# A change to a kernel

A Trainium2 kernel in Tile. Each change is traced through the code before it is run; then its result is given, and at the end why.

## The kernel

This version passes the check below. Lines that stand in the diff are not repeated here, as marked.

~~~python
from contextlib import ExitStack
import concourse.bass as bass
import concourse.tile as tile
from concourse import mybir
from concourse.masks import make_identity
from concourse._compat import with_exitstack
F32 = mybir.dt.float32
FR = mybir.dt.float32r
AF = mybir.ActivationFunctionType
ALU = mybir.AluOpType
ET = mybir.EngineType
AX = mybir.AxisListType
PSUM = bass.MemoryType.PSUM
X_A11, X_A12, X_A22, X_S1, X_S2, X_S3, X_S4 = range(7)
W_B11, W_B22, W_B21, W_T1, W_T2, W_T3, W_T4 = range(7)
PROD = {
    1: (X_A11, W_B11),
    2: (X_A12, W_B21),
    3: (X_S4, W_B22),
    4: (X_A22, W_T4),
    5: (X_S1, W_T1),
    6: (X_S2, W_T2),
    7: (X_S3, W_T3),
}
@with_exitstack
def kernel_body(
    ctx: ExitStack,
    tc: tile.TileContext,
    x: bass.AP,
    cx: bass.AP,
    Wq: bass.AP,
    bq: bass.AP,
    Wk: bass.AP,
    bk: bass.AP,
    Wv: bass.AP,
    bv: bass.AP,
    w_router: bass.AP,
    w_gating: bass.AP,
    w_gate: bass.AP,
    w_up: bass.AP,
    w_down: bass.AP,
    out: bass.AP,
):
    nc = tc.nc
    P = 128
    B, TQ, D = x.shape
    TK = cx.shape[1]
    E, _, FF = w_gate.shape
    KC = D // P
    NJ = FF // (2 * P)
    NT = B * TQ
    KT = 125
    NK = TK // KT
    G = 4
    GT = G * TQ
    NH = 2
    HT = NT // NH
    HB = B // NH
    N = HT // 2
    NTT = HT // P
    SCALE = 1.0 / 16.0
    EPS = 1e-5
# ... lines 63 to 78 stand in the diff
        n = 1
        for s in shape[1:]:
            n *= s
        v = t[: shape[0], :n]
# ... lines 83 to 89 stand in the diff
    make_identity(nc, ident)
    nhalf = cpool.tile([P, G], F32, name="nhalf")
# ... lines 92 to 129 stand in the diff
        nc.scalar.dma_start(wn[:, 0], Wq.rearrange("(c p) d -> p c d", p=P))
        nc.sync.dma_start(wn[:, 1], Wk.rearrange("(c p) d -> p c d", p=P))
        row(b_b[:, 0], bq)
# ... lines 133 to 144 stand in the diff
        for s in range(2):
            for j in range(KC):
                ps = psa([P, D], f"ps_w{s}{j}")
                for i in range(KC):
                    nc.tensor.transpose(
                        ps[:, i * P : (i + 1) * P], wn[:, s, i, j * P : (j + 1) * P], ident
                    )
                nc.scalar.copy(wT[:, s, j, :], ps)
    def join_weights():
        for i in range(KC):
            ps = psa([P, D], f"ps_m{i}")
            for j in range(KC):
                nc.tensor.matmul(
                    ps, wT[:, 0, j, i * P : (i + 1) * P], wT[:, 1, j, :],
                    start=(j == 0), stop=(j == KC - 1),
# ... lines 160 to 166 stand in the diff
                op0=ALU.mult, op1=ALU.add, accum_out=r_sb[:, i : i + 1],
            )
        nc.vector.tensor_tensor_reduce(
            out=junk, in0=b_b[:, 1], in1=b_b[:, 0], scale=1.0, scalar=0.0,
            op0=ALU.mult, op1=ALU.add, accum_out=bqk_b,
        )
    def join_key_bias():
        ps = psa([P, D], "ps_vb")
        for j in range(KC):
            nc.tensor.matmul(
                ps, bkb[:, j, :], wT[:, 0, j, :], start=(j == 0), stop=(j == KC - 1)
            )
        nc.vector.tensor_copy(v_b, ps)
    qkT = {}
    cs = {}
    def attn_group(g):
        xt = xg[g]
        st = spool.tile([TQ, G, nc.vector.BN_STATS_DIM], F32, tag="st4", name=f"sta{g}", bufs=2)
        mv = spool.tile([TQ, G, nc.vector.BN_AGGR_DIM], F32, tag="mv4", name=f"mva{g}", bufs=2)
# ... lines 186 to 219 stand in the diff
                    ps, m_sb[:, k, m * P : (m + 1) * P], xnT[:, k, :],
                    start=(k == 0), stop=(k == KC - 1),
                )
# ... lines 223 to 286 stand in the diff
                nc.tensor.matmul(
# ... lines 288 to 306 stand in the diff
        t0 = b * TQ
        while t0 < (b + 1) * TQ:
            tt, p0 = divmod(t0, P)
            n = min(P - p0, (b + 1) * TQ - t0)
            nc.sync.dma_start(acc[tt][p0 : p0 + n, :], x1[t0 - b * TQ : t0 - b * TQ + n, :])
            t0 += n
        st = spool.tile([TQ, nc.vector.BN_STATS_DIM], F32, tag="st1", name=f"stb{b}")
        mv = spool.tile([TQ, nc.vector.BN_AGGR_DIM], F32, tag="mv1", name=f"mvb{b}")
        nc.vector.bn_stats(st, x1)
        nc.vector.bn_aggr(mv, st)
# ... lines 317 to 375 stand in the diff
        nc.vector.reduce_sum(ps_, pr, axis=AX.X)
        nc.vector.tensor_scalar_add(ps_, ps_, 1e-9)
        nc.vector.reciprocal(ps_, ps_)
# ... lines 379 to 445 stand in the diff
        opening = t // 2 not in bk_
        if opening:
            gather(t // 2)
            bk_[t // 2] = psum(f"D{t // 2}", f"pd{h}_{e}_{t // 2}")
# ... lines 450 to 456 stand in the diff
            done.setdefault(t // 2, []).append((h, e, t, pd))
    def gather(bank, aside=False):
        if len(done.get(bank, ())) < min(2, NTT - 2 * bank):
            return
        for h, e, t, pd in done.pop(bank):
# ... lines 462 to 468 stand in the diff
                nc.vector.scalar_tensor_tensor(
                    acc[tt], pd, w, acc[tt], op0=ALU.mult, op1=ALU.add
                )
        if e == E - 1:
            t0 = (h * NTT + 2 * bank) * P
            a = accs[h, bank]
            nc.sync.dma_start(
# ... lines 476 to 485 stand in the diff
    def unwritten(d):
        n, _, _, fi, t = d[:5]
        halves = ((0,), (0, 1), (1,))[(t > 2) + (t > 3)]
        return n == newest[0] and any(f"hlo{T}{1 - fi}" in carry for T in halves)
    newest = [None]
    owed = [0]
    def fill(k, old_only=False):
        owed[0] += k
        while owed[0] and len(downs) > KEEP and not unwritten(downs[0]) and not (
            old_only and downs[0][0] == newest[0]
        ):
            down_group()
            owed[0] -= 1
# ... lines 499 to 508 stand in the diff
    def finish(*names):
        for name in names:
            if name in carry:
                carry.pop(name)()
    def parts(hid, blk):
        T, F = blk
        return [t[:, T * N : (T + 1) * N] for t in hid[F]]
    def keep_hidden(hid, blk):
        hi, lo = parts(hid, blk)
        s = sg[blk]
        nc.scalar.copy(hi, s)
        carry["hlo%d%d" % blk] = lambda: nc.vector.tensor_sub(lo, s, f(hi))
    def put_off(hid, blk, src):
        s = sg[blk]
        hi, lo = parts(hid, blk)
        carry["hf%d%d" % blk] = lambda: nc.vector.tensor_mul(s, s, src)
# ... lines 525 to 628 stand in the diff
        else:
            carry["silu01"] = lambda: silu(n, (0, 1), c12)
        if up:
            T_OF = (range(0, 3), range(4, NTT), range(3, 4))
            order = [(0, t) for t in T_OF[0]]
            order += [(1, t) for t in T_OF[1]]
            order += [(0, t) for t in T_OF[1]] + [(0, 3)]
            order += [(1, t) for t in T_OF[0]] + [(1, 3)]
            if n == len(steps) - 1:
                order.append(order.pop(order.index((0, NTT - 1))))
            seen = set()
# ... lines 640 to 679 stand in the diff
    nc.vector.tensor_copy(bkb, bk_c.unsqueeze(2).to_broadcast([P, KC, P]))
    join_biases()
    turn_weights()
    join_weights()
    go(groups[0], 2)
    batch(0, 2)
    go(groups[0], 2)
    join_key_bias()
    nc.scalar.copy(wv_hi, wv)
    nc.gpsimd.tensor_sub(wv_lo, wv, f(wv_hi))
    batch(1, 2)
    go(groups[0], 2)
    groups[1] = attn_group(1)
    go(groups[1], 3)
    batch(2, 2)
    batch(0)
# ... lines 696 to 805 stand in the diff
    "L0_ffn_w_down",
]
_OUTS = [((16, 112, 256), "float32")]
def kernel(**inputs):
    import numpy as _np
    import concourse.bacc as _bacc
    import concourse.tile as _tile
    from concourse import mybir as _mybir
    from concourse.bass_utils import run_bass_kernel_spmd as _run
    nc = _bacc.Bacc("TRN2", target_bir_lowering=False, num_devices=1)
    arrays, args = {}, []
    for name in _INS:
        a = _np.ascontiguousarray(inputs[name])
        arrays[f"in_{name}_dram"] = a
        args.append(
            nc.dram_tensor(
                f"in_{name}_dram", a.shape, _mybir.dt.from_np(a.dtype), kind="ExternalInput"
            ).ap()
        )
    for i, (shape, dtype) in enumerate(_OUTS):
        dt = _mybir.dt.from_np(_np.dtype(dtype))
        args.append(nc.dram_tensor(f"out_{i}_dram", shape, dt, kind="ExternalOutput").ap())
    with _tile.TileContext(nc) as tc:
        kernel_body(tc, *args)
    r = _run(nc, [arrays], core_ids=[0])
    got = tuple(r.results[0][f"out_{i}_dram"] for i in range(len(_OUTS)))
    return got[0]
~~~

## The check

Each version is built for the chip and then run in the instruction-level simulator with its race detector on. The run must end, and the outputs must be finite and agree with the reference within bounds. A version can fail by a data race, a semaphore race, a deadlock, NaN or inf, wrong values, a read of memory that it has not written, or a refusal by the build. The simulator fills memory that was never written with NaN and refuses most reads of bytes that still belong to an earlier tile. Tile gives a tile its slot at its first write; tiles of one tag take their slots in the order in which the code first writes them, while other ready work may be reordered; a deadlock over slots is found when the kernel is built. The race detector takes semaphore waits and drains, with what follows from them, as order. Queue order serves between TensorE's matmuls and transposes, except in the row-tile case below; on another engine it does not order a compute instruction's write after an earlier compute instruction's read, whatever the distance. It also counts as data races, when nothing orders them, two engines on one PSUM bank and 32-partition quadrant, reads included; two matmuls from different row tiles of one tiling mode into one bank and quadrant; and two Pool instructions in which different Q7 cores both read or both write the same 16 partitions, the cores being counted from each operand's start partition. A wait on an engine's compute instruction covers its earlier compute instructions. Most reads of SBUF or PSUM bytes last written under another tensor's name are refused, padding included.

## Change 1, to the kernel above

~~~diff
--- before.py
+++ after.py
@@ -63,16 +63,16 @@
     out_f = out.rearrange("b t d -> (b t) d")
     cpool = ctx.enter_context(tc.tile_pool(name="const", bufs=1))
     fpool = ctx.enter_context(tc.tile_pool(name="ffn", bufs=2))
-    apool = ctx.enter_context(tc.tile_pool(name="attn", bufs=2))
     spool = ctx.enter_context(tc.tile_pool(name="small", bufs=3))
     pspool = ctx.enter_context(tc.tile_pool(name="ps", bufs=1, space=PSUM))
+    ctx.enter_context(tc.manual_schedule(engines={ET.PE, ET.DVE, ET.Activation, ET.Pool}))
+    V, GP = nc.vector, nc.gpsimd
     PASSES = ((0, 0), (0, 1), (1, 0))
     def f(t):
         return t.bitcast(F32)
     def psum(tag, name):
         return pspool.tile([P, 512], F32, tag=tag, name=name)
-    TAGS_ALL = ["a", "A", "B", "C", "D0", "D1", "D2", "D3"]
-    tags = {"list": TAGS_ALL, "n": 0}
+    tags = {"list": ["A", "B", "C", "E", "D0", "D1", "D2", "D3"], "n": 0}
     def psa(shape, name):
         t = psum(tags["list"][tags["n"] % len(tags["list"])], name)
         tags["n"] += 1
@@ -83,7 +83,10 @@
         if len(shape) == 3:
             v = v.rearrange("p (a b) -> p a b", a=shape[1])
         return v
-    zero = fpool.tile([P, 256], F32, tag="y", name="zero", bufs=3)
+    BUFS = {"w": 8, "d": 4, "hhi": 4, "hlo": 4, "s": 11, "v1": 2, "raw": 3, "rawd": 2, "tt": 2, "y": 3}
+    def buf(tag, shape, name, dtype=F32):
+        return fpool.tile(shape, dtype, tag=tag, name=name, bufs=BUFS[tag])
+    zero = buf("y", [P, 256], "zero")
     nc.vector.memset(zero, 0.0)
     zero = zero.bitcast(mybir.dt.bfloat16)
     ident = cpool.tile([P, P], F32, name="ident")
@@ -92,38 +95,52 @@
     nc.vector.memset(nhalf, -0.5)
     warm = cpool.tile([P, G], F32, name="warm")
     nc.scalar.activation(warm, nhalf, AF.Exp)
-    xs_hi = [cpool.tile([P, N], FR, name=f"xs_hi{i}") for i in range(7)]
-    xs_lo = [cpool.tile([P, N], FR, name=f"xs_lo{i}") for i in range(7)]
-    x1T = cpool.tile([P, KC, HT], F32, name="x1T")
+    xs_hi = [[cpool.tile([P, N], FR, name=f"xs_hi{h}{i}") for i in range(7)] for h in range(NH)]
+    xs_lo = [[cpool.tile([P, N], FR, name=f"xs_lo{h}{i}") for i in range(7)] for h in range(NH)]
     pairs = [(h, b, min(2, NTT - 2 * b)) for h in range(NH) for b in range((NTT + 1) // 2)]
     accs = {(h, b): cpool.tile([P, n, D], F32, name=f"acc{h}{b}") for h, b, n in pairs}
     acc = [accs[h, b][:, i, :] for h, b, n in pairs for i in range(n)]
     cw = cpool.tile([P, NT // P, E], F32, name="cw")
-    wv_hi = cpool.tile([P, KC, D], FR, name="wv_hi")
-    wv_lo = cpool.tile([P, KC, D], FR, name="wv_lo")
-    m_sb = cpool.tile([P, KC, D], F32, name="m_sb")
     r_sb = cpool.tile([P, KC], F32, name="r_sb")
-    bv_b = cpool.tile([P, D], F32, name="bv_b")
-    v_b = cpool.tile([P, D], F32, name="v_b")
     bqk_b = cpool.tile([P, 1], F32, name="bqk_b")
     wr = cpool.tile([P, KC, 2 * E], F32, name="wr")
+    WF = 2 * 7 * P
+    wide = [buf("w", [P, WF], f"wide{i}") for i in range(7)]
+    qk_b = [wide[0][:, i * KC * GT : (i + 1) * KC * GT] for i in range(2)]
+    late = [wide[i] for i in (3, 1, 2)]
+    xg_b = [t[:TQ, : G * D] for t in late]
+    ctx_b = [t[:KT, G * D : G * D + NK * D] for t in late]
+    xnT_b = wide[4][:, : KC * GT]
+    x1_b = [wide[4][:TQ, KC * GT + i * D : KC * GT + (i + 1) * D] for i in range(3)]
+    x1T = [wide[5 + h].rearrange("p (k t) -> p k t", k=KC) for h in range(NH)]
+    wn = buf("d", [P, 2, KC, D], "wn")
+    wT = buf("d", [P, 2, KC, D], "wT")
+    wv_b = buf("d", [P, 2, KC, D], "wv_b", FR)
+    wv_hi, wv_lo = wv_b[:, 0], wv_b[:, 1]
+    mix = buf("d", [P, 4, D], "mix")
+    m_sb, bv_b, v_b = mix[:, :KC], mix[:, KC], mix[:, KC + 1]
+    b_b = buf("rawd", [P, 2, D], "b_b")
+    wv = buf("rawd", [P, KC, D], "wv")
+    bk_c = spool.tile([P, KC], F32, tag="bk_c", name="bk_c", bufs=1)
+    junk = cpool.tile([P, D], F32, name="junk")
+    bkb = buf("y", [P, D], "bkb").rearrange("p (k q) -> p k q", k=KC)
     xg = {}
     ctxs = {}
     def load_x(g):
-        t = apool.tile([TQ, G, D], F32, tag="xg", name=f"xg{g}", bufs=3)
+        t = xg_b[g % 3].rearrange("t (b d) -> t b d", b=G)
         nc.sync.dma_start(t, x[g * G : (g + 1) * G].rearrange("b t d -> t b d"))
         xg[g] = t
-    def load_ctx(b, pool=apool, tag="ctx", bufs=2):
-        t = pool.tile([KT, NK, D], F32, tag=tag, name=f"ctx{b}", bufs=bufs)
-        nc.sync.dma_start(t, cx[b].rearrange("(c p) d -> p c d", p=KT))
+    CB = 11
+    def load_ctx(b):
+        i = b % CB
+        if i < 8:
+            t = buf(("hhi", "hlo")[i % 2], [KT, NK, D], f"ctx{b}")
+        else:
+            t = ctx_b[i - 8].rearrange("p (c d) -> p c d", c=NK)
+        src = cx[b].rearrange("(p c) d -> p c d", c=NK)
+        nc.sync.dma_start(t[:TQ], src[:TQ])
+        nc.sync.dma_start(t[TQ:], src[TQ:])
         ctxs[b] = t
-    wn = fpool.tile([P, 2, KC, D], F32, tag="hhi", name="wn", bufs=4)
-    wT = fpool.tile([P, 2, KC, D], F32, tag="hlo", name="wT", bufs=4)
-    bk_c = spool.tile([P, KC], F32, tag="bk_c", name="bk_c", bufs=1)
-    b_b = fpool.tile([P, 2, D], F32, tag="dhi", name="b_b", bufs=2)
-    bkb = fpool.tile([P, D], F32, tag="y", name="bkb", bufs=3)
-    bkb = bkb.rearrange("p (k q) -> p k q", k=KC)
-    wv = fpool.tile([P, KC, D], F32, tag="rawd", name="wv", bufs=2)
     def load_weights():
         def row(t, v):
             nc.sync.dma_start(t, v.rearrange("(o d) -> o d", o=1).to_broadcast([P, D]))
@@ -133,12 +150,12 @@
         with nc.allow_non_contiguous_dma(reason="bias columns"):
             nc.sync.dma_start(bk_c, bk.rearrange("(c p) -> p c", p=P))
         row(b_b[:, 1], bk)
-        ctx_early(0)
-        ctx_early(1)
+        load_ctx(0)
+        load_ctx(1)
         row(bv_b, bv)
-        ctx_early(2)
+        load_ctx(2)
         nc.sync.dma_start(wv, Wv.rearrange("(c p) d -> p c d", p=P))
-        ctx_early(3)
+        load_ctx(3)
         nc.sync.dma_start(wr[:, :, :E], w_router.rearrange("(c p) e -> p c e", p=P))
         nc.sync.dma_start(wr[:, :, E:], w_gating.rearrange("(c p) e -> p c e", p=P))
     def turn_weights():
@@ -160,7 +177,6 @@
                 )
             nc.scalar.copy(m_sb[:, i, :], ps)
     def join_biases():
-        junk = apool.tile([P, D], F32, tag="junk", name="junkb", bufs=1)
         for i in range(KC):
             nc.vector.tensor_tensor_reduce(
                 out=junk, in0=wn[:, 1, i, :], in1=b_b[:, 0], scale=1.0, scalar=0.0,
@@ -186,34 +202,34 @@
         rs = spool.tile([TQ, G], F32, tag="rs4", name=f"rsa{g}", bufs=2)
         for i in range(G):
             if i % 2 == 0:
-                yield "rest", 1
+                yield
             nc.vector.bn_stats(st[:, i, :], xt[:, i, :])
             nc.vector.bn_aggr(mv[:, i, :], st[:, i, :])
         nc.vector.tensor_scalar_add(rs, mv[:, :, 1], EPS)
         nc.gpsimd.tensor_tensor(rs, rs, nhalf[:TQ, :G], op=ALU.pow)
-        xn = apool.tile([TQ, G, D], F32, tag="xn", name=f"xn{g}", bufs=1)
+        xn2 = [buf("tt", [TQ, 2, D], f"xn{g}_{i}") for i in range(2)]
+        xn = [xn2[i // 2][:, i % 2, :] for i in range(G)]
         for i in range(G):
             if i % 2 == 0:
-                yield "rest", 1
+                yield
             nc.vector.tensor_scalar(
-                xn[:, i, :], xt[:, i, :], mv[:, i, 0:1], rs[:, i : i + 1],
+                xn[i], xt[:, i, :], mv[:, i, 0:1], rs[:, i : i + 1],
                 op0=ALU.subtract, op1=ALU.mult,
             )
             nc.gpsimd.tensor_add(xt[:, i, :], xt[:, i, :], bv_b[:TQ])
-        xnT = apool.tile([P, KC, GT], F32, tag="xnT", name=f"xnT{g}", bufs=1)
+        xnT = xnT_b.rearrange("p (k t) -> p k t", k=KC)
         c = spool.tile([TQ, G], F32, tag="c", name=f"c{g}", bufs=2)
-        junk = apool.tile([TQ, D], F32, tag="junk", name=f"junk{g}", bufs=1)
         for k in range(KC):
-            yield "end", None
+            yield
             ps = psa([P, GT], f"ps_xT{g}_{k}")
             for i in range(G):
                 nc.tensor.transpose(
-                    ps[:, i * TQ : (i + 1) * TQ], xn[:, i, k * P : (k + 1) * P], ident[:TQ, :TQ]
+                    ps[:, i * TQ : (i + 1) * TQ], xn[i][:, k * P : (k + 1) * P], ident[:TQ, :TQ]
                 )
             nc.scalar.copy(xnT[:, k, :], ps)
-        qk = apool.tile([P, KC, GT], F32, tag="qkT", name=f"qkT{g}")
+        qk = qk_b[g % 2].rearrange("p (k t) -> p k t", k=KC)
         for m in range(KC):
-            yield "end", None
+            yield
             ps = psa([P, GT], f"ps_qk{g}_{m}")
             for k in range(KC):
                 nc.tensor.matmul(
@@ -223,64 +239,50 @@
             nc.scalar.activation(qk[:, m, :], ps, AF.Identity, bias=r_sb[:, m : m + 1])
             for i in range(2 * m, 2 * m + 2):
                 nc.vector.tensor_tensor_reduce(
-                    out=junk, in0=xn[:, i, :], in1=v_b[:TQ], scale=1.0, scalar=0.0,
+                    out=junk[:TQ], in0=xn[i], in1=v_b[:TQ], scale=1.0, scalar=0.0,
                     op0=ALU.mult, op1=ALU.add, accum_out=c[:, i : i + 1],
                 )
         nc.vector.tensor_scalar(c, c, bqk_b[:TQ], None, op0=ALU.add)
         cs[g] = c
         qkT[g] = qk
-    def attn_batch(b, spread):
+    def attn_batch(b):
         g, i = divmod(b, G)
         ct = ctxs[b]
-        if spread:
-            t = apool.tile([P, KC, TK], F32, tag="ctT", name=f"ctT{b}", bufs=1)
-            ctT = [t[:, k, :] for k in range(KC)]
-        else:
-            ctT = [tmp("s", f"ctT{b}_{k}", 11)[:, :TK] for k in range(KC)]
+        ctT = [buf("s", [P, TK], f"ctT{b}_{k}") for k in range(KC)]
         for k in range(KC):
-            yield (("end", 1), ("mid", 0))[k]
             ps = psa([P, TK], f"ps_cT{b}_{k}")
             for c in range(NK):
                 nc.tensor.transpose(
                     ps[:, c * KT : (c + 1) * KT], ct[:, c, k * P : (k + 1) * P], ident[:KT, :KT]
                 )
             nc.scalar.copy(ctT[k], ps)
-        yield "end", 0
-        while g not in qkT:
-            yield "end", 0
+            yield
         sc = psa([TQ, TK], f"ps_s{b}")
         for k in range(KC):
             nc.tensor.matmul(
                 sc, qkT[g][:, k, i * TQ : (i + 1) * TQ], ctT[k],
                 start=(k == 0), stop=(k == KC - 1),
             )
-        if spread:
-            yield "head", 1
         mx = spool.tile([TQ, 1], F32, tag="mx", name=f"mx{b}")
         nc.vector.reduce_max(mx, sc, axis=AX.X)
         cb = cs[g][:, i : i + 1]
         nc.vector.tensor_scalar(mx, mx, cb, None, op0=ALU.add)
         nb = spool.tile([TQ, 1], F32, tag="nb", name=f"nb{b}")
         nc.vector.tensor_scalar(nb, cb, mx, SCALE, op0=ALU.subtract, op1=ALU.mult)
-        yield "act", 1
-        p = apool.tile([TQ, TK], F32, tag="p", name=f"p{b}")
+        yield
+        p = buf("s", [TQ, TK], f"p{b}")
         l = spool.tile([TQ, 1], F32, tag="l", name=f"l{b}")
         nc.scalar.activation(p, sc, AF.Exp, bias=nb, scale=SCALE, accum_out=l)
-        if spread:
-            nc.scalar.activation(warm, nhalf, AF.Silu)
-        yield "end", 1
-        pT = apool.tile([KT, NK, TQ], F32, tag="pT", name=f"pT{b}")
+        yield
+        pT = buf("s", [KT, NK, TQ], f"pT{b}")
         ps = psa([KT, NK, TQ], f"ps_pT{b}")
         for c in range(NK):
             nc.tensor.transpose(ps[:, c, :], p[:, c * KT : (c + 1) * KT], ident[:TQ, :TQ])
-        if spread:
-            yield "act", 0
         nc.scalar.copy(pT, ps)
         rl = spool.tile([TQ, 1], F32, tag="rl", name=f"rl{b}")
         nc.vector.reciprocal(rl, l)
-        yield "mid", 0
-        aT_hi = apool.tile([P, KC, TQ], FR, tag="aT_hi", name=f"aTh{b}", bufs=1)
-        aT_lo = apool.tile([P, KC, TQ], FR, tag="aT_lo", name=f"aTl{b}", bufs=1)
+        yield
+        aT = buf("v1", [P, 2, KC, TQ], f"aT{b}", FR)
         ps = psa([P, KC, TQ], f"ps_aT{b}")
         for k in range(KC):
             for c in range(NK):
@@ -288,19 +290,17 @@
                     ps[:, k, :], ct[:, c, k * P : (k + 1) * P], pT[:, c, :],
                     start=(c == 0), stop=(c == NK - 1),
                 )
-        nc.scalar.copy(aT_hi, ps)
-        nc.vector.tensor_sub(aT_lo, ps, f(aT_hi))
-        yield "end", 1
+        nc.scalar.copy(aT[:, 0], ps)
+        nc.vector.tensor_sub(aT[:, 1], ps, f(aT[:, 0]))
+        yield
         po = psa([TQ, D], f"ps_o{b}")
         for k in range(KC):
             for s, (a, w) in enumerate(PASSES):
                 nc.tensor.matmul(
-                    po, (aT_hi, aT_lo)[a][:, k, :], (wv_hi, wv_lo)[w][:, k, :],
+                    po, aT[:, a, k, :], (wv_hi, wv_lo)[w][:, k, :],
                     start=(k == 0 and s == 0), stop=(k == KC - 1 and s == 2),
                 )
-        if spread or b >= HB:
-            yield "rest", 0
-        x1 = apool.tile([TQ, D], F32, tag="x1", name=f"x1_{b}", bufs=2)
+        x1 = x1_b[b % 3]
         nc.vector.scalar_tensor_tensor(
             x1, po, rl, xg[g][:, i, :], op0=ALU.mult, op1=ALU.add
         )
@@ -317,59 +317,63 @@
         rs = spool.tile([TQ, 1], F32, tag="rs1", name=f"rsb{b}")
         nc.vector.tensor_scalar_add(rs, mv[:, 1:2], EPS)
         nc.gpsimd.tensor_tensor(rs, rs, nhalf[:TQ, :1], op=ALU.pow)
-        yield "tail", 0
-        x1n = apool.tile([TQ, D], F32, tag="x1n", name=f"x1n{b}", bufs=2)
+        yield
+        x1n = buf("y", [TQ, D], f"x1n{b}")
         nc.vector.tensor_scalar(x1n, x1, mv[:, 0:1], rs, op0=ALU.subtract, op1=ALU.mult)
-        yield "mid", 1
+        yield
         ps = psa([P, KC, TQ], f"ps_x1T{b}")
         for k in range(KC):
             nc.tensor.transpose(ps[:, k, :], x1n[:, k * P : (k + 1) * P], ident[:TQ, :TQ])
-        cols = slice((b % HB) * TQ, (b % HB + 1) * TQ)
-        nc.scalar.copy(x1T[:, :, cols], ps)
-    def blocks_of_x(c0, c1):
-        return [x1T[:, k, s * N + c0 : s * N + c1] for s in range(2) for k in range(KC)]
-    def split_x(i, src, c0, c1, eng):
-        nc.scalar.copy(xs_hi[i][:, c0:c1], src)
-        eng.tensor_sub(xs_lo[i][:, c0:c1], src, f(xs_hi[i][:, c0:c1]))
-    def logits(ps, *tiles):
-        for j in tiles:
+        h, at = divmod(b, HB)
+        nc.scalar.copy(x1T[h][:, :, at * TQ : (at + 1) * TQ], ps)
+        yield
+    def blocks_of_x(h, c0, c1):
+        return [x1T[h][:, k, s * N + c0 : s * N + c1] for s in range(2) for k in range(KC)]
+    def split_x(h, i, src, c0, c1, eng):
+        nc.scalar.copy(xs_hi[h][i][:, c0:c1], src)
+        eng.tensor_sub(xs_lo[h][i][:, c0:c1], src, f(xs_hi[h][i][:, c0:c1]))
+    def sums(b, eng):
+        h = b // HB
+        c0 = (b % HB - HB // 2) * TQ
+        c1 = c0 + TQ
+        a11, a12, a21, a22 = blocks_of_x(h, c0, c1)
+        t = buf("s", [P, 4, TQ], f"sx{b}")
+        s1, s2, s3, s4 = (t[:, i, :] for i in range(4))
+        nc.vector.tensor_add(s1, a21, a22)
+        nc.vector.tensor_sub(s2, s1, a11)
+        split_x(h, X_S2, s2, c0, c1, eng)
+        nc.vector.tensor_sub(s3, a11, a21)
+        split_x(h, X_S1, s1, c0, c1, eng)
+        nc.vector.tensor_sub(s4, a12, s2)
+        split_x(h, X_S3, s3, c0, c1, eng)
+        split_x(h, X_A22, a22, c0, c1, eng)
+        split_x(h, X_S4, s4, c0, c1, eng)
+    def route(h):
+        ps = psa([P, NTT, 2 * E], f"ps_lg{h}")
+        for j in range(NTT):
             for k in range(KC):
                 nc.tensor.matmul(
-                    ps[:, j, :], x1T[:, k, j * P : (j + 1) * P], wr[:, k, :],
+                    ps[:, j, :], x1T[h][:, k, j * P : (j + 1) * P], wr[:, k, :],
                     start=(k == 0), stop=(k == KC - 1),
                 )
-    def route(h):
-        if h == 0:
-            ps = psum("D3", "ps_lg0")[:, : NTT * 2 * E].rearrange("p (j s) -> p j s", j=NTT)
-            logits(ps, *range(0, 2))
-            yield
-            logits(ps, *range(2, 3))
-            yield "act", 0
-            logits(ps, *range(3, 5))
-            yield "end", 0
-            logits(ps, *range(5, NTT))
-        else:
-            yield "mid", 1
-            ps = psa([P, NTT, 2 * E], "ps_lg1")
-            logits(ps, *range(0, 4))
-            yield "end", 1
-            logits(ps, *range(4, NTT))
+            if j == 3:
+                yield
         lg = spool.tile([P, NTT, 2, E], F32, tag="lg", name=f"lg{h}", bufs=1)
         nc.scalar.copy(lg, ps.rearrange("p j (s e) -> p j s e", s=2))
-        yield "rest", 1
         mx = spool.tile([P, NTT, 2], F32, tag="lmx", name=f"lmx{h}", bufs=1)
         nc.vector.reduce_max(mx, lg, axis=AX.X)
         nc.vector.tensor_sub(lg, lg, mx.unsqueeze(3).to_broadcast([P, NTT, 2, E]))
-        yield "act", 1
+        yield
         nc.scalar.activation(lg[:, :, 0, :], lg[:, :, 0, :], AF.Exp)
         nc.scalar.activation(lg[:, :, 1, :], lg[:, :, 1, :], AF.Exp, scale=10.0)
-        nc.scalar.activation(warm, nhalf, AF.Silu)
-        yield "rest", 1
+        if h == NH - 1:
+            nc.scalar.activation(warm, nhalf, AF.Silu)
+        yield
         sm = spool.tile([P, NTT, 2], F32, tag="lsm", name=f"lsm{h}", bufs=1)
         nc.vector.reduce_sum(sm, lg, axis=AX.X)
         nc.vector.reciprocal(sm, sm)
         nc.vector.tensor_mul(lg, lg, sm.unsqueeze(3).to_broadcast([P, NTT, 2, E]))
-        yield "rest", 1
+        yield
         pr = spool.tile([P, NTT, E], F32, tag="lpr", name=f"lpr{h}", bufs=1)
         nc.vector.tensor_mul(pr, lg[:, :, 0, :], lg[:, :, 1, :])
         ps_ = spool.tile([P, NTT], F32, tag="lps", name=f"lps{h}", bufs=1)
@@ -379,67 +383,84 @@
         nc.vector.tensor_mul(
             cw[:, h * NTT : (h + 1) * NTT, :], pr, ps_.unsqueeze(2).to_broadcast([P, NTT, E])
         )
-    steps = [(h, e, j, m) for h in range(NH) for e in range(E) for j in range(NJ) for m in range(2)]
+        yield
+    steps = [(e, h, j, m) for e in range(E) for h in range(NH) for j in range(NJ) for m in range(2)]
+    PER = 2 * NJ
+    NW = E * PER
     wts = {}
     wds = {}
     raws = {}
-    def load_raw(n):
-        if n >= len(steps) or n in raws:
-            return
-        h, e, j, m = steps[n]
-        src = (w_gate, w_up)[m]
+    rawds = {}
+    tts = {}
+    def load_raw(k):
+        e, i = divmod(k, PER)
+        j, m = divmod(i, 2)
         fs = slice(2 * j * P, (2 * j + 2) * P)
-        raw = fpool.tile([P, 4, P], F32, tag="raw", name=f"raw{n}", bufs=4)
+        raw = buf("raw", [P, 4, P], f"raw{k}")
         nc.sync.dma_start(
             raw.rearrange("p (k s) f -> p k (s f)", k=KC),
-            src[e, :, fs].rearrange("(k p) f -> p k f", p=P),
+            (w_gate, w_up)[m][e, :, fs].rearrange("(k p) f -> p k f", p=P),
         )
-        rd = None
-        if m == 1:
-            rd = fpool.tile([P, 2, D], F32, tag="rawd", name=f"rawd{n}", bufs=2)
-            nc.sync.dma_start(rd, w_down[e, fs, :].rearrange("(s p) d -> p s d", p=P))
-        raws[n] = (raw, rd)
-    def load_t(n):
-        if n >= len(steps):
-            return
-        load_raw(n)
-        raw = raws[n][0]
-        b12, b11, b22, b21 = (raw[:, i, :] for i in range(4))
-        tt = fpool.tile([P, 4, P], F32, tag="tt", name=f"tt{n}", bufs=2)
+        raws[k] = raw
+    def load_rawd(q):
+        e, j = divmod(q, NJ)
+        fs = slice(2 * j * P, (2 * j + 2) * P)
+        rawds[q] = buf("rawd", [P, 2, D], f"rawd{q}")
+        nc.sync.dma_start(rawds[q], w_down[e, fs, :].rearrange("(s p) d -> p s d", p=P))
+    def load_t(k):
+        b12, b11, b22, b21 = (raws[k][:, i, :] for i in range(4))
+        tt = buf("tt", [P, 4, P], f"tt{k}")
         t1, t2, t3, t4 = (tt[:, i, :] for i in range(4))
         nc.gpsimd.tensor_sub(t1, b12, b11)
         nc.gpsimd.tensor_sub(t3, b22, b12)
         nc.gpsimd.tensor_sub(t2, b22, t1)
         nc.gpsimd.tensor_sub(t4, b21, t2)
-        hi = fpool.tile([P, 7, P], FR, tag="whi", name=f"whi{n}", bufs=3)
-        lo = fpool.tile([P, 7, P], FR, tag="wlo", name=f"wlo{n}", bufs=3)
-        wts[n] = (hi, lo)
-        tts[n] = tt
-    def wparts(n):
-        return ((slice(0, 3), raws[n][0][:, 1:4]), (slice(3, 7), tts[n]))
-    def load_hi(n, part):
-        if n < len(steps):
-            d, w = wparts(n)[part]
-            nc.scalar.copy(wts[n][0][:, d], w)
-    def load_lo(n):
-        if n < len(steps) and n not in ready:
-            ready.add(n)
-            for d, w in wparts(n):
-                nc.gpsimd.tensor_sub(wts[n][1][:, d], w, f(wts[n][0][:, d]))
-    ready = set()
-    tts = {}
-    def load_d(n):
-        rd = raws[n][1]
-        dhi = fpool.tile([P, 2, D], FR, tag="dhi", name=f"dhi{n}", bufs=2)
-        dlo = fpool.tile([P, 2, D], FR, tag="dlo", name=f"dlo{n}", bufs=2)
-        nc.scalar.copy(dhi, rd)
-        nc.gpsimd.tensor_sub(dlo, rd, f(dhi))
-        wds[n] = (dhi, dlo)
+        tts[k] = tt
+    def wparts(k):
+        return ((slice(0, 3), raws[k][:, 1:4]), (slice(3, 7), tts[k]))
+    def load_hi(k, part):
+        if k not in wts:
+            t = buf("w", [P, 2, 7, P], f"w{k}", FR)
+            wts[k] = (t[:, 0], t[:, 1])
+        d, w = wparts(k)[part]
+        nc.scalar.copy(wts[k][0][:, d], w)
+    def load_lo(k):
+        for d, w in wparts(k):
+            nc.gpsimd.tensor_sub(wts[k][1][:, d], w, f(wts[k][0][:, d]))
+    def load_d(q):
+        t = buf("d", [P, 2, 2, D], f"wd{q}", FR)
+        nc.scalar.copy(t[:, 0], rawds[q])
+        nc.gpsimd.tensor_sub(t[:, 1], rawds[q], f(t[:, 0]))
+        wds[q] = (t[:, 0], t[:, 1])
+    todo = {}
+    def plan(n, what, k):
+        todo.setdefault((n, what), []).append(k)
+    for k in range(NW):
+        e, i = divmod(k, PER)
+        if e == 0:
+            n = i - 2
+            plan(n - 1, "raw", k)
+        else:
+            n = 2 * PER * (e - 1) + PER + (2, 4, 6, 7, 8, 10, 12, 13)[i]
+            plan(n - 2, "raw", k)
+        plan(n if e == 0 else n - 1, "t", k)
+        plan(n, "hi", k)
+        plan(n + 1, "lo", k)
+    for q in range(E * NJ):
+        e, j = divmod(q, NJ)
+        n = 2 * j + 1 if e == 0 else 2 * PER * (e - 1) + PER + 2 * j + 7
+        plan(n - 3, "rawd", q)
+        plan(n, "d", q)
+    def due(n, what, *more):
+        for k in todo.pop((n, what), ()):
+            {"raw": load_raw, "rawd": load_rawd, "t": load_t, "lo": load_lo, "d": load_d,
+             "hi": load_hi}[what](k, *more)
     downs = []
     banks = {}
     done = {}
     def down_group():
-        n, h, e, fi, t, hs, first, last = downs.pop(0)
+        n, h, q, fi, t, hs, first, last = downs.pop(0)
+        e = q // NJ
         if (h, e) not in banks:
             banks[(h, e)] = {}
         bk_ = banks[(h, e)]
@@ -450,7 +471,7 @@
         pd = bk_[t // 2][:, (t % 2) * D : (t % 2 + 1) * D]
         for s, (a, w) in enumerate(PASSES):
             nc.tensor.matmul(
-                pd, hs[a][:, t * P : (t + 1) * P], wds[n][w][:, fi, :],
+                pd, hs[a][:, t * P : (t + 1) * P], wds[q][w][:, fi, :],
                 start=(opening and s == 0), stop=(last and s == 2), skip_group_check=True,
             )
         if last:
@@ -462,7 +483,7 @@
             tt = h * NTT + t
             w = cw[:, tt, e : e + 1]
             if aside:
-                y = fpool.tile([P, D], F32, tag="y", name=f"y{h}_{e}_{t}", bufs=3)
+                y = buf("y", [P, D], f"y{h}_{e}_{t}")
                 nc.scalar.activation(y, pd, AF.Copy, scale=w)
                 nc.gpsimd.tensor_add(acc[tt], acc[tt], y)
             else:
@@ -476,10 +497,12 @@
                 out_f[t0 : t0 + a.shape[1] * P, :].rearrange("(t p) d -> p t d", p=P), a
             )
     def prod(n, ps, i, start, stop):
+        e, h, j, m = steps[n]
+        w_ = wts[e * PER + 2 * j + m]
         xi, wi = PROD[i]
         for s, (w, a) in enumerate(PASSES):
             nc.tensor.matmul(
-                ps, wts[n][w][:, wi, :], (xs_hi, xs_lo)[a][xi],
+                ps, w_[w][:, wi, :], (xs_hi, xs_lo)[a][h][xi],
                 start=(start and s == 0), stop=(stop and s == 2), skip_group_check=True,
             )
     KEEP = 6
@@ -499,10 +522,10 @@
         if len(downs) <= KEEP:
             owed[0] = 0
     sg = {}
-    def tmp(tag, n, bufs=1):
-        return fpool.tile([P, N], F32, tag=tag, name=f"{tag}_{n}", bufs=bufs)
+    def tmp(tag, n):
+        return buf(tag, [P, N], f"{tag}_{n}")
     def silu(n, blk, src):
-        s = tmp("s", f"{n}s", 11) if blk == (0, 0) else src
+        s = tmp("s", f"{n}s") if blk == (0, 0) else src
         nc.scalar.activation(s, src, AF.Silu)
         sg[blk] = s
     carry = {}
@@ -525,104 +548,92 @@
         carry["hhi%d%d" % blk] = lambda: nc.scalar.copy(hi, s)
         carry["hlo%d%d" % blk] = lambda: nc.vector.tensor_sub(lo, s, f(hi))
     waiting = []
-    def offer(place, kind):
-        for it in waiting:
-            if it[1][0] == place and it[1][1] in (kind, None):
-                it[1] = next(it[0], None)
-                if it[1] is None:
-                    waiting.remove(it)
-                return
-    def background(gen):
-        waiting.append([gen, next(gen)])
-    def step(n, new_x=None):
-        h, e, j, m = steps[n]
+    def offer(n=1):
+        while n and waiting:
+            try:
+                next(waiting[0])
+                n -= 1
+            except StopIteration:
+                waiting.pop(0)
+    def step(n):
+        e, h, j, m = steps[n]
         up = m == 1
-        load_raw(n + 3)
-        load_t(n + 2)
-        load_lo(n + 1)
+        for what in ("lo", "raw", "rawd", "t"):
+            due(n, what)
+        hi_now = list(todo.get((n, "hi"), ()))
+        todo.pop((n, "hi"), None)
+        def hi(part):
+            for k in hi_now:
+                load_hi(k, part)
         if up:
             hid = [
                 (
-                    fpool.tile([P, HT], FR, tag="hhi", name=f"hhi{n}_{F}", bufs=4),
-                    fpool.tile([P, HT], FR, tag="hlo", name=f"hlo{n}_{F}", bufs=4),
+                    buf("hhi", [P, HT], f"hhi{n}_{F}", FR),
+                    buf("hlo", [P, HT], f"hlo{n}_{F}", FR),
                 )
                 for F in range(2)
             ]
-        def renew(*blocks):
-            if new_x:
-                for k in blocks:
-                    new_x(k)
-        pa, pb, pc = (psum(t, f"p{t}{n}")[:, :N] for t in "ABC")
-        finish("hf10", "hf01", "lo_S3")
+        pa, pb, pc, pe = (psum(t, f"p{t}{n}")[:, :N] for t in "ABCE")
+        finish("hf10", "hf01")
         if up:
             finish("hlo11")
             gather(1)
-        offer("head", m)
+        offer()
         prod(n, pa, 1, True, False)
-        v1 = tmp("v1", n, 2)
+        v1 = tmp("v1", n)
         nc.scalar.copy(v1, pa)
         finish("silu01", "hhi10", "hhi01")
-        offer("act", m)
-        renew("A11")
-        prod(n, pb, 6, True, False)
-        w16 = tmp("s", f"{n}w", 11)
+        offer()
+        prod(n, pb, 6, True, True)
+        w16 = tmp("s", f"{n}w")
         nc.vector.tensor_add(w16, v1, pb)
         if up:
             finish("hlo10")
             newest[0] = n
-            finish("lo_A11")
         else:
             finish("hlo00", "hlo01")
             gather(2, True)
-        load_hi(n + 2, 0)
-        renew("S2")
+        hi(0)
         prod(n, pc, 5, True, False)
         fill(1, not up)
         prod(n, pa, 2, False, True)
         if up:
             nc.vector.tensor_mul(sg[(0, 0)], sg[(0, 0)], pa)
-            load_hi(n + 2, 1)
-            load_d(n)
-            renew("S1")
+            hi(1)
+            due(n, "d")
         else:
             silu(n, (0, 0), pa)
             gather(3, True)
-            load_hi(n + 2, 1)
-        prod(n, pb, 7, False, False)
-        u3 = tmp("s", f"{n}u", 11)
-        nc.vector.tensor_add(u3, v1, pb)
-        c22 = u3
+            hi(1)
+        prod(n, pe, 7, True, True)
+        u3 = tmp("s", f"{n}u")
+        nc.vector.tensor_add(u3, w16, pe)
+        c22 = tmp("s", f"{n}c22")
         nc.vector.tensor_add(c22, u3, pc)
-        crowded = any(it[1] == ("rest", 0) for it in waiting)
-        offer("rest", m)
+        offer()
         fill(2)
-        offer("mid", m)
+        offer()
         fill(1)
         if up:
             keep_hidden(hid, (0, 0))
-            renew("A12")
         else:
-            gather(0, crowded)
+            gather(0)
             silu(n, (1, 1), c22)
-        prod(n, pb, 4, False, True)
-        c21 = tmp("s", f"{n}c", 11)
-        nc.vector.tensor_add(c21, v1, pb)
+        prod(n, pb, 4, True, True)
+        c21 = u3
+        nc.vector.tensor_add(c21, u3, pb)
         if up:
             nc.vector.tensor_mul(sg[(1, 1)], sg[(1, 1)], c22)
             keep_hidden(hid, (1, 1))
-            finish("lo_S1")
-            offer("tail", m)
-            renew("S3", "A22")
         else:
             silu(n, (1, 0), c21)
-            offer("tail", m)
+        offer()
         fill(2)
         prod(n, pc, 3, False, True)
         c12 = w16
         nc.vector.tensor_add(c12, w16, pc)
         fill(1)
-        offer("end", m)
-        renew("S4")
+        offer()
         if up:
             for blk, src in (((1, 0), c21), ((0, 1), c12)):
                 put_off(hid, blk, src)
@@ -640,40 +651,44 @@
             for F, t in order:
                 last = j == NJ - 1 and t in seen
                 seen.add(t)
-                downs.append((n, h, e, 1 - F, t, hid[F], j == 0, last))
-    ctx.enter_context(tc.manual_schedule(engines={ET.PE, ET.DVE, ET.Activation, ET.Pool}))
-    V, GP = nc.vector, nc.gpsimd
+                downs.append((n, h, e * NJ + j, 1 - F, t, hid[F], j == 0, last))
     WARM = 8
-    idle = psum("a", "idle")
+    idle = psum("A", "idle")
     def go(gen, n=1):
         for _ in range(n):
             next(gen, None)
-    def ctx_early(b):
-        load_ctx(b, fpool, ("hhi", "hlo")[b % 2], 4)
-    FIRST = HB + 2
-    start = [max(0, 2 * b - 2) for b in range(FIRST)]
+    start = [max(0, 2 * b - 2) for b in range(B)]
+    LAST = start[B - 1] + 8
     load_x(0)
     load_weights()
     load_x(1)
-    ctx_early(4)
+    load_ctx(4)
     load_x(2)
+    for b in range(5, CB):
+        load_ctx(b)
     groups = {0: attn_group(0)}
     batches = {}
-    at = [0] * FIRST
+    at = [0] * B
     def batch(b, n=1):
         if at[b] == 0:
-            batches[b] = attn_batch(b, False)
-            next(batches[b])
+            batches[b] = attn_batch(b)
         go(batches[b], n)
         at[b] += n
     def tick(t, order=(3, 4, 2, 5, 6, 0, 1, 8, 7)):
         for s in order:
-            for b in range(FIRST):
-                if t - start[b] == s == at[b] and not (b >= HB and s == 8):
+            for b in range(B):
+                if t - start[b] == s == at[b]:
                     batch(b)
-        for b in range(5, FIRST):
-            if t == start[b] - 4:
-                ctx_early(b)
+        for b in range(CB, B):
+            if t == start[b - CB] + 6:
+                load_ctx(b)
+        for b in range(B):
+            if b % HB >= HB // 2 and t == start[b] + 8:
+                sums(b, GP)
+            if b % HB == HB // 2 - 1 and t == start[b] + 9:
+                h = b // HB
+                for i in range(2):
+                    split_x(h, (X_A11, X_A12)[i], blocks_of_x(h, 0, N)[i], 0, N, GP)
     for _ in range(WARM):
         nc.tensor.matmul(idle, zero[:, :P], zero, start=True, stop=True)
     go(groups[0], 3)
@@ -696,110 +711,62 @@
     batch(1)
     batch(3, 2)
     batch(2)
-    a_sum = []
-    for tag in ("whi", "wlo"):
-        t = fpool.tile([P, 2, N], F32, tag=tag, name=f"sx{tag}", bufs=3)
-        a_sum += [t[:, 0, :], t[:, 1, :]]
-    def sums(b, eng):
-        c0 = (b - HB // 2) * TQ
-        c1 = c0 + TQ
-        a11, a12, a21, a22 = blocks_of_x(c0, c1)
-        s1, s2, s3, s4 = (t[:, c0:c1] for t in a_sum)
-        nc.vector.tensor_add(s1, a21, a22)
-        nc.vector.tensor_sub(s2, s1, a11)
-        split_x(X_S2, s2, c0, c1, eng)
-        nc.vector.tensor_sub(s3, a11, a21)
-        split_x(X_S1, s1, c0, c1, eng)
-        nc.vector.tensor_sub(s4, a12, s2)
-        split_x(X_S3, s3, c0, c1, eng)
-        split_x(X_A22, a22, c0, c1, eng)
-        split_x(X_S4, s4, c0, c1, eng)
-    last = start[HB - 1] + 8
-    tags["list"] = [t for t in TAGS_ALL if t != "D3"]
-    router = route(0)
-    for t in range(3, last - 1):
-        if t == last - 2:
-            go(router)
-        tick(t, (6, 4, 2, 0, 8) if t == last - 2 else (3, 4, 2, 5, 6, 0, 1, 8, 7))
+    T_STEP = LAST - 4
+    routers = [route(h) for h in range(NH)]
+    for t in range(3, T_STEP):
+        tick(t)
         go(groups[1], {3: 2, 5: 1, 6: 1, 7: 2}.get(t, 0))
-        if t == 8:
-            groups[2] = attn_group(2)
-        if 8 <= t <= 15:
-            go(groups[2], 2 if t == 8 else 1)
-        if t in (6, 8):
-            load_t(t // 2 - 3)
-        if t in (9, 11):
-            load_hi(t // 2 - 4, 0)
-            load_hi(t // 2 - 4, 1)
-        if t == 10:
-            load_lo(0)
+        for g in (2, 3):
+            if t == 8 * g - 8:
+                groups[g] = attn_group(g)
+            if 8 * g - 8 <= t <= 8 * g - 1:
+                go(groups[g], 2 if t == 8 * g - 8 else 1)
         if t == 11:
             load_x(3)
-        if t in (12, 14):
-            i = t // 2 - 6
-            split_x((X_A11, X_A12)[i], blocks_of_x(0, N)[i], 0, N, GP)
-        if t in (last - 5, last - 3):
-            sums(HB - 4 + (t - last + 5) // 2, GP)
-    tick(last - 1, (3,))
-    sums(HB - 2, GP)
-    tick(last - 1, (7,))
-    tick(last - 1, (5, 4, 6))
-    go(router)
-    tick(last, (8,))
-    sums(HB - 1, V)
-    tick(last)
-    tags["list"] = ["D2"]
-    def second_half():
-        yield "mid", 0
-        yield from batches[HB + 1]
-        for b in range(FIRST, B):
-            if b + 1 < B:
-                load_ctx(b + 1)
-            yield from attn_batch(b, True)
-        yield from route(1)
-        yield from sums_later()
-    def sums_later():
-        a11, a12, a21, a22 = blocks_of_x(0, N)
-        for i in range(2):
-            t = apool.tile([P, KC, GT], F32, tag="qkT", name=f"sx{i}b")
-            a_sum[2 * i], a_sum[2 * i + 1] = t[:, 0, :], t[:, 1, :]
-        s1, s2, s3, s4 = a_sum
-        for o, u, v, op in (
-            (s1, a21, a22, ALU.add), (s2, s1, a11, ALU.subtract),
-            (s3, a11, a21, ALU.subtract), (s4, a12, s2, ALU.subtract),
-        ):
-            if o is not s2 and o is not s4:
-                yield "rest", 1
-            nc.gpsimd.tensor_tensor(o, u, v, op=op)
-    def new_x(name):
-        a11, a12, a21, a22 = blocks_of_x(0, N)
-        s1, s2, s3, s4 = a_sum
-        i, src = {
-            "A11": (X_A11, a11), "A12": (X_A12, a12), "A22": (X_A22, a22), "S1": (X_S1, s1),
-            "S2": (X_S2, s2), "S3": (X_S3, s3), "S4": (X_S4, s4),
-        }[name]
-        nc.scalar.copy(xs_hi[i], src)
-        if name in ("A11", "S1", "S3"):
-            carry["lo_" + name] = lambda: V.tensor_sub(xs_lo[i], src, f(xs_hi[i]))
-        else:
-            GP.tensor_sub(xs_lo[i], src, f(xs_hi[i]))
-    load_ctx(FIRST)
-    per_half = len(steps) // NH
+        if start[HB - 1] + 9 <= t:
+            go(routers[0])
+        if t == 12:
+            due(-3, "raw")
+            due(-2, "raw")
+            due(-2, "rawd")
+        if t in (25, 27):
+            due((t - 25) // 2 - 2, "t")
+        if t == 28:
+            due(-1, "raw")
+        if t == 29:
+            for part in range(2):
+                load_hi(0, part)
+            todo.pop((-2, "hi"))
+        if t == 31:
+            due(-1, "lo")
+    def rest():
+        for t in range(T_STEP, LAST + 1):
+            for s in (3, 4, 2, 5, 6, 0, 1, 8, 7):
+                for b in range(B):
+                    if t - start[b] == s == at[b]:
+                        batch(b)
+                        yield
+            for b in (B - 2, B - 1):
+                if t == start[b] + 8:
+                    sums(b, GP)
+                    yield
+        yield from routers[1]
+    tags["list"] = ["D0", "D1", "D2", "D3"]
+    waiting.append(rest())
+    for part in range(2):
+        load_hi(1, part)
+    todo.pop((-1, "hi"))
     for n in range(len(steps)):
-        if n == 0:
-            waiting += [[router, ("act", 0)], [batches[HB], ("rest", 0)]]
-            background(second_half())
-            background(attn_group(3))
+        step(n)
         if n == 1:
-            tags["list"] = ["a"]
-        assert not (waiting and n == per_half - 1)
-        step(n, new_x if n == per_half - 1 else None)
+            offer(99)
     KEEP = 0
     finish("hlo00", "hf10", "hlo11", "hhi10", "hf01", "hhi01", "hlo10", "hlo01")
     while downs:
         down_group()
         for bank in range(4):
             gather(bank)
+    assert not todo, todo
 _INS = [
     "x", "ctx_1024", "L0_xattn_Wq", "L0_xattn_bq", "L0_xattn_Wk", "L0_xattn_bk", "L0_xattn_Wv",
     "L0_xattn_bv", "L0_ffn_w_router", "L0_ffn_w_gating", "L0_ffn_w_gate", "L0_ffn_w_up",
~~~

### Trace

1. Hunks in order.
- Pools: `apool` goes; `manual_schedule` moves to the top; PSUM tags become A, B, C, E, D0–D3.
- `BUFS`/`buf`: tags w 8, d 4, hhi/hlo 4, s 11, v1 2, raw 3, rawd 2, tt 2, y 3.
- `xs_hi`/`xs_lo` become one set of 7 per half; `wide0..6` (tag w) hold qk, xg, ctx, xnT, x1 and `x1T` per half.
- `load_ctx` uses 11 places, view `(p c)`, two DMAs.
- `attn_group`, `attn_batch`: scratch moves to tt, s, v1, y and the wide tiles; yields lose labels.
- `split_x` takes a half; `sums` and `route` work on one half's tiles.
- Steps become expert-outer; weights are loaded once per expert, through `todo`.
- `step`: bank E for product 7; `offer` pulls from one generator.
- Driver: all 16 batches by `tick`; the last ticks move into `rest()`.

2. Numbers. `_OUTS` gives B=16, TQ=112, D=256, so KC=2, NT=1792, HT=896, HB=8, N=448, NTT=7, GT=448. `ctx_b` slices 1024 to 1024+NK·256 of WF=1792, and the former 448-column `[:, :TK]` also caps TK at 448. NK=3 fits exactly.

3. Does `(p c)` against the former `(c p)` change the result? It permutes keys. Scores use `ct[:, c, ...]` for ctT, and the value product uses the same `ct[:, c, ...]` with `pT[:, c, :]`. Softmax sums over all keys, so both sides permute together. The two DMAs cover partitions 0–111 and 112–124.

4. Space, in bytes per partition. xs: 28·1792=50176; acc: 14336; w: 57344; d: 16384; hhi+hlo: 28672; s: 19712; v1: 3584; raw: 6144; rawd, tt: 4096 each; y: 3072. Sum 207616. ident and junk add 1536, giving 209152. The small tiles depend on E, whose value is not printed; with E near 8 they come to roughly 2600, about 211750 against about 212,800. Tight, but no overflow is shown.

5. Slots of w. `wide0..6` take seven, w0 (t=29) the eighth. `load_hi(1)` comes before the steps and needs a freed wide tile. `start[b]=2b-2`, and a batch's stage 8 is at start+8, so by t=31 batches up to 12 (22+8=30) are done. wide1 holds xg1 and ctx9, wide2 holds xg2 and ctx10; both are finished. wide5 is `x1T[0]`, read last by `routers[0]`, which is advanced from t=21 and exhausted about six trips later. Three slots thus serve w1, w2 (n=0) and w3 (n=1). w4 comes at n=2, after `offer(99)` in n=1 drains `rest()`. No cycle here.

6. Slots of raw and tt. raw3 is loaded at n=0 and needs raw0 free; `load_lo(0)` is issued at t=31 by `due(-1, "lo")`. tt2 at n=0 needs tt0, freed by that same call. xn pairs of group 3 end by t=23, before `load_t(0)` at t=25. For hhi, the pair made at n=1 needs ctx6 and ctx11, both finished before `T_STEP`.

7. Stages of `attn_batch`: yields after ctT k=0, k=1, then nb, p, pT, aT, rs, x1n, x1T. Nine resumptions, 0 to 8; `x1T[h]` columns are written in stage 8, at t=start+8. `sums(b, GP)` must follow that stage for each b with `b % HB >= HB // 2`, that is b=4..7 and 12..15.

8. Who calls `sums`? `tick` does, under `t == start[b] + 8`, and `rest` does, under `for b in (B - 2, B - 1)`. First half: b=4..7 have start 6, 8, 10, 12, so t=14, 16, 18, 20, all inside the loop.

9. Second half. `start` is 22, 24, 26, 28 for b=12..15, so the calls are due at t=30, 32, 34, 36. `LAST = start[B - 1] + 8` = 36 and `T_STEP = LAST - 4` = 32. `for t in range(3, T_STEP)` ends at t=31, so `tick` calls `sums(12)` at 30 and never sees 32. In `rest`, t runs 32..36, but its `sums` loop names only b=14 (t=34) and b=15 (t=36). Is b=13 called elsewhere? The lines shown after step 9's loop call no `sums`, and `rest` contains its own copy of the batch loop rather than `tick`. Batch 13's stage 8 does run in `rest` at t=32, but its sums do not follow.

10. What remains unwritten: for b=13, `c0 = (13 % 8 - 4) * 112` = 112, c1 = 224. Columns 112..223 of `xs_hi[1]` and `xs_lo[1]` for S1, S2, S3, S4 and A22 are written only by `split_x` inside `sums(13)`. The call at t=29 (`start[11] + 9`) fills A11 and A12 only, over 0..N. These are const-pool tiles with their own bytes, and no other printed line writes them.

11. Who reads them? Half-1 steps begin at n=PER. `prod(n, pa, 1, ...)` reads A11, which is whole. `prod(n, pb, 6, True, True)` has `PROD[6] = (X_S2, W_T2)` and reads `(xs_hi, xs_lo)[a][h][xi]` over all 448 columns, the unwritten 112 included. That read is certain on every schedule.

12. Remaining places. Product 7 in bank E: `w16 = v1 + pb` is P1+P6, `u3 = w16 + pe`, c22 adds pc, c21 is u3 plus P4, c12 is w16 plus P5 and P3. This is algebraically consistent, and pe and pc are separate banks. The PSUM tag list for `psa` in the steps is D0–D3, shared with the down groups. The first down group needs `downs`, filled at the end of n=1, after which `offer(99)` empties the attention work.

13. Forecast. The missing call for batch 13 leaves never-written SBUF that the first product 6 of the second half must read. With memory filled by NaN, NaN in p6 and the output would follow; the first event is the read itself. The tight space total and slot order are only possible faults. The forecast is failure by a read of memory never written, with NaN as its visible form.

Verdict before the run: it reads memory that it has not written, or goes out of bounds (chance of passing: 4 in 100).

### Result

The version read memory that it had not written, or went out of bounds.

~~~text
RuntimeError: Attempt to read data for sbuf tensor xs_hi14_91 (id: 21) accessed memory that's partially uninitialized
~~~

## Trying a fix

Step 9 found the fault: `rest` never calls `sums(13)`. In `xs_hi14_91`, the digits 14 after `xs_hi` are half 1, index 4, `X_S2`, whose gap step 10 gives. The repaired loop covers `B - HB // 2` to 15; batch 12's t=30 precedes `T_STEP`, so nothing repeats.

~~~diff
--- before.py
+++ after.py
@@ -747,5 +747,5 @@
                         batch(b)
                         yield
-            for b in (B - 2, B - 1):
+            for b in range(B - HB // 2, B):
                 if t == start[b] + 8:
                     sums(b, GP)
~~~

At t=32 `sums(13)` follows batch 13's stage 8 and fills columns 112 to 223 of all five operands in half 1. It adds one yield, which `offer(99)` still drains, and one short-lived `s` tile among 11 slots, where the steps and attention hold about nine at once. The space total is unchanged. The remaining risk is a race or wrong value in the second half that the stopped run never reached. Chance of passing: 85 in 100.

The patched version passed the check.

The patched version passed, which confirms the cause and shows that nothing later in the second half fails the check; it was not run on a chip. The patch cures the fault, because the missing operands are now computed. It gives up nothing of the change, adds no order beyond what the new `sums` call, its `s` tile and its yield bring, and the one hunk was tested alone. The printed lines show no other place to mend.

## Why change 1 failed

The rule is the check's own: a matmul's read of memory that the kernel has not written, as here, is refused. Before the change, `new_x` rewrote each operand of the second half whole, from `blocks_of_x(0, N)`, so no batch had to be named for it. With a set of tiles per half, filled batch by batch, each of the four calls became necessary.

No chip run was made; one would multiply whatever those SBUF bytes held into half-1 results.

The trace in hindsight. Steps 8 to 10 decided it: counting the due times against the end of the loop and the two batches named in `rest()`. Step 11 also predicted the first read, product 6 on `X_S2`, which the message confirms. The small-tile total in step 4 rested on a guess, "with E near 8", since E is not printed; the patched version keeps those buffers, so the space does fit. It also settles the slot order of steps 5 and 6 as far as the build and simulator test it. Step 13 was right about the read but wrong to name NaN as its visible form: the refusal came at the read, before any output existed.

To carry over. When a loop's tail is moved into a second driver that carries its own copy of the side calls, list every index due at or after the cut and check that one of the two drivers still makes its call before the first read of what it writes.
